# A change to a kernel

A Trainium2 kernel in Tile. Each change is traced through the code before it is run; then its result is given, and at the end why.

## The reference

~~~python
import numpy as np
import jax
import jax.numpy as jnp
def _softmax(x, axis=-1):
    return jax.nn.softmax(x, axis=axis)
def _gelu(x):
    return jax.nn.gelu(x, approximate=True)
def _silu(x):
    return jax.nn.silu(x)
def _sigmoid(x):
    return jax.nn.sigmoid(x)
def _layernorm(x, axis=-1, eps=1e-05):
    m = jnp.mean(x, axis=axis, keepdims=True)
    v = jnp.var(x, axis=axis, keepdims=True)
    return (x - m) / jnp.sqrt(v + eps)
def _scatter_add(tgt, idx, src, axis=0):
    return tgt.at[idx].add(src)
def _segment_sum(src, seg, n):
    return jax.ops.segment_sum(src, seg, n)
kernel_name = 'mk_gnn_preln_d2_gnn_r8_844b83'
def setup_inputs(seed: int=0):
    np.random.seed(seed)
    _w = jnp.asarray
    def _rec_inputs():
        import jax
        import jax.numpy as jnp
        _gk = jax.random.key(seed)
        x = -0.0002117 + 1 * jax.random.normal(jax.random.fold_in(_gk, 1), (6250, 512), jnp.float32)
        src = jax.random.randint(jax.random.fold_in(_gk, 2), (100000,), 0, 6250, jnp.int32)
        dst = jnp.minimum((6250 * jax.random.uniform(jax.random.fold_in(_gk, 3), (100000,)) ** 2.0).astype(jnp.int32), 49999)
        _o = jnp.argsort(dst, stable=True)
        src = src[_o]
        dst = dst[_o]
        edge_attr_8 = jax.random.uniform(jax.random.fold_in(_gk, 13), (100000, 8), jnp.float32, 0.0, 1)
        return (x, src, dst, edge_attr_8)
    x, src, dst, edge_attr_8 = _rec_inputs()
    def _L0_gnn_setup():
        import jax, jax.numpy as jnp
        import numpy as np
        N = 6250
        E = 100000
        IN_DIM = 512
        OUT_DIM = 64
        NUM_HEADS = 8
        NEG_SLOPE = 0.2
        key = jax.random.key(seed)
        ks = jax.random.split(key, 8)
        feat = jax.random.normal(ks[0], (N, IN_DIM), dtype=jnp.float32)
        dist = jax.random.uniform(ks[1], (E, NUM_HEADS), dtype=jnp.float32)
        src = jax.random.randint(ks[2], (E,), 0, N, dtype=jnp.int32)
        dst = jax.random.randint(ks[3], (E,), 0, N, dtype=jnp.int32)
        W = jax.random.normal(ks[4], (NUM_HEADS * OUT_DIM, IN_DIM), dtype=jnp.float32) / np.sqrt(IN_DIM)
        b = jax.random.normal(ks[5], (NUM_HEADS * OUT_DIM,), dtype=jnp.float32) * 0.01
        w_att_src = jax.random.normal(ks[6], (NUM_HEADS, OUT_DIM), dtype=jnp.float32)
        w_att_dst = jax.random.normal(ks[7], (NUM_HEADS, OUT_DIM), dtype=jnp.float32)
        return {'feat': feat, 'dist': dist, 'src': src, 'dst': dst, 'W': W, 'b': b, 'w_att_src': w_att_src, 'w_att_dst': w_att_dst}
    _L0_gnn_all = _L0_gnn_setup()
    _L0_gnn_in = {k: v for k, v in _L0_gnn_all.items() if k in ('W', 'b', 'w_att_src', 'w_att_dst')}
    del _L0_gnn_all
    def _L1_gnn_setup():
        import jax, jax.numpy as jnp
        import numpy as np
        N_NODES = 1250
        N_EDGES = 20000
        IN_DIM = 512
        OUT_DIM = 512
        LN_EPS = 1e-05
        key = jax.random.key(seed)
        k_x, k_src, k_ws, k_wn = jax.random.split(key, 4)
        x = jax.random.normal(k_x, (N_NODES, IN_DIM), dtype=jnp.float32)
        edge_src = jax.random.randint(k_src, (N_EDGES,), 0, N_NODES, dtype=jnp.int32)
        edge_dst = jnp.repeat(jnp.arange(N_NODES, dtype=jnp.int32), N_EDGES // N_NODES)
        deg = jnp.full((N_NODES,), float(N_EDGES // N_NODES), dtype=jnp.float32)
        scale = 1.0 / np.sqrt(IN_DIM)
        W_self = jax.random.normal(k_ws, (OUT_DIM, IN_DIM), dtype=jnp.float32) * scale
        W_neigh = jax.random.normal(k_wn, (OUT_DIM, IN_DIM), dtype=jnp.float32) * scale
        bias = jnp.zeros((OUT_DIM,), dtype=jnp.float32)
        gamma = jnp.ones((OUT_DIM,), dtype=jnp.float32)
        beta = jnp.zeros((OUT_DIM,), dtype=jnp.float32)
        return {'x': x, 'edge_src': edge_src, 'edge_dst': edge_dst, 'deg': deg, 'W_self': W_self, 'W_neigh': W_neigh, 'bias': bias, 'gamma': gamma, 'beta': beta}
    _L1_gnn_all = _L1_gnn_setup()
    _L1_gnn_in = {k: v for k, v in _L1_gnn_all.items() if k in ('W_self', 'W_neigh', 'bias', 'gamma', 'beta')}
    del _L1_gnn_all
    return {'x': x, 'src': src, 'dst': dst, 'edge_attr_8': edge_attr_8, 'L0_gnn_W': _L0_gnn_in['W'], 'L0_gnn_b': _L0_gnn_in['b'], 'L0_gnn_w_att_src': _L0_gnn_in['w_att_src'], 'L0_gnn_w_att_dst': _L0_gnn_in['w_att_dst'], 'L1_gnn_W_self': _L1_gnn_in['W_self'], 'L1_gnn_W_neigh': _L1_gnn_in['W_neigh'], 'L1_gnn_bias': _L1_gnn_in['bias'], 'L1_gnn_gamma': _L1_gnn_in['gamma'], 'L1_gnn_beta': _L1_gnn_in['beta']}
def reference(x, src, dst, edge_attr_8, L0_gnn_W, L0_gnn_b, L0_gnn_w_att_src, L0_gnn_w_att_dst, L1_gnn_W_self, L1_gnn_W_neigh, L1_gnn_bias, L1_gnn_gamma, L1_gnn_beta):
    import jax
    import jax.numpy as jnp
    def _L0_gnn_ref(feat, dist, src, dst, W, b, w_att_src, w_att_dst):
        import jax, jax.numpy as jnp
        import numpy as np
        N = 6250
        E = 100000
        IN_DIM = 512
        OUT_DIM = 64
        NUM_HEADS = 8
        NEG_SLOPE = 0.2
        h = jax.nn.leaky_relu(feat @ W.T + b, negative_slope=NEG_SLOPE)
        h = h.reshape(N, NUM_HEADS, OUT_DIM)
        e_src = jnp.sum(h * w_att_src, axis=-1)
        e_dst = jnp.sum(h * w_att_dst, axis=-1)
        e = jax.nn.leaky_relu(e_src[src] + e_dst[dst], negative_slope=NEG_SLOPE)
        m = jax.ops.segment_max(e, dst, num_segments=N)
        ex = jnp.exp(e - m[dst])
        s = jax.ops.segment_sum(ex, dst, num_segments=N)
        a = ex / s[dst] * dist
        msg = h[src] * a[:, :, None]
        out = jax.ops.segment_sum(msg, dst, num_segments=N)
        return out.reshape(N, NUM_HEADS * OUT_DIM)
    def _L1_gnn_ref(x, edge_src, edge_dst, deg, W_self, W_neigh, bias, gamma, beta):
        import jax, jax.numpy as jnp
        import numpy as np
        N_NODES = 1250
        N_EDGES = 20000
        IN_DIM = 512
        OUT_DIM = 512
        LN_EPS = 1e-05
        n = x.shape[0]
        h_self = jnp.einsum('nd,od->no', x, W_self)
        neigh_sum = jax.ops.segment_sum(x[edge_src], edge_dst, num_segments=n)
        neigh_mean = neigh_sum / jnp.maximum(deg, 1.0)[:, None]
        h_neigh = jnp.einsum('nd,od->no', neigh_mean, W_neigh)
        h = h_self + h_neigh + bias
        mu = jnp.mean(h, axis=-1, keepdims=True)
        var = jnp.mean(jnp.square(h - mu), axis=-1, keepdims=True)
        h = (h - mu) * jax.lax.rsqrt(var + LN_EPS)
        return h * gamma + beta
    deg = jnp.maximum(jax.ops.segment_sum(jnp.ones(dst.shape, jnp.float32), dst, num_segments=6250), 1.0)
    h = jnp.maximum(_layernorm(x, axis=-1), 0.0)
    x = x + _L0_gnn_ref(h, edge_attr_8, src, dst, L0_gnn_W, L0_gnn_b, L0_gnn_w_att_src, L0_gnn_w_att_dst)
    h = jnp.maximum(_layernorm(x, axis=-1), 0.0)
    x = x + _L1_gnn_ref(h, src, dst, deg, L1_gnn_W_self, L1_gnn_W_neigh, L1_gnn_bias, L1_gnn_gamma, L1_gnn_beta)
    return x
_drawn_inputs = setup_inputs
def setup_inputs(seed=0):
    import zlib
    import numpy as np
    out = dict(_drawn_inputs(seed))
    spreads = {'L1_gnn_bias': (0.0, 0.1), 'L1_gnn_gamma': (1.0, 0.2), 'L1_gnn_beta': (0.0, 0.1)}
    factors = {'L0_gnn_b': 8.0}
    for name, (base, spread) in spreads.items():
        noise = np.random.default_rng([zlib.crc32(name.encode()), seed]).standard_normal(out[name].shape)
        drawn = base * np.exp(spread * noise) if base else spread * noise
        out[name] = jnp.asarray(drawn.astype(out[name].dtype))
    for name, factor in factors.items():
        out[name] = (out[name] * factor).astype(out[name].dtype)
    return out
~~~

## The kernel

This version passes the check below. Parts that the changes do not touch are left out, as marked.

~~~python
from contextlib import ExitStack
import concourse.bass as bass
import concourse.tile as tile
from concourse import mybir
from concourse.bass import ds
from concourse._compat import with_exitstack
FT = mybir.dt.float32
FR = mybir.dt.float32r
I32 = mybir.dt.int32
AF = mybir.ActivationFunctionType
OP = mybir.AluOpType
AX = mybir.AxisListType
N, D, E, H = 6250, 512, 100000, 8
NT = 49
NP = 57 * 128
SPARE = 49
NQ = 4
NL = 196
ES = NL * 128
T = 3
NW = 66
M = 64
LA = 2
NB = 4
KR = 9
PADE = E + 25440
PADROW = NP - 1
S0, SA_, SB = 9, 6, 7
SLOT = {S0 + SB * a + b: a * SA_ + b for a in range(10) for b in range(SA_) if S0 + SB * a + b < NW}
TS = 6
LATES = 7
# ... lines 32 to 37 stand in the diff
EPS = 1e-5
@with_exitstack
def gnn_kernel(ctx, tc, x, srcp, dstp, attrp, wt0, b0, wsrc, wdst, wts, wtn, bias1, gamma1, beta1, out):
    nc = tc.nc
    V, A, G, S, P = nc.vector, nc.scalar, nc.gpsimd, nc.sync, nc.tensor
    order = ExitStack()
    order.enter_context(tc.manual_schedule())
    def dram(name, shape, dt=FT):
# ... lines 46 to 54 stand in the diff
    ps = ctx.enter_context(tc.tile_pool(name="ps", bufs=1, space=bass.MemoryType.PSUM))
    def bank(tag, bufs=1):
        if tag == "m":
            m_[0] ^= 1
            tag, bufs = ("b", "f")[m_[0]], 1
        return ps.tile([128, 512], FT, name="ps_" + tag, tag=tag, bufs=bufs)
    w_ = [0]
# ... lines 62 to 67 left out
    wp = pro.enter_context(tc.tile_pool(name="wp", bufs=1))
    A.preload_act_table_set("natural_log_exp_and_others")
    jp = wp.tile([128, 128], I32, name="jp")
    G.iota(jp, pattern=[[1, 128]], base=0, channel_multiplier=-1)
# ... lines 72 to 74 left out
    G.iota(iota, pattern=[[1, 256]], base=0, channel_multiplier=0, allow_small_or_imprecise_dtypes=True)
# ... lines 76 to 87 left out
    for i in range(2):
        t_ = con.tile([128, H + 1], FT, name=f"rhsf{i}")
        V.tensor_copy(t_, diag)
        rhsf.append(t_)
    exs = []
    for i in range(2):
        t_ = con.tile([128, T, NQ, H + 1], FT, name=f"ex{i}")
        V.memset(t_, 1.0)
        exs.append(t_)
    edb = []
    for i in range(6):
        t_ = con.tile([128, NQ * H], FT, name=f"edb{i}")
        G.memset(t_, 0.0)
        edb.append(t_)
    slc = con.tile([128, NS + 1, 12], FT, name="slc")
    pcol = con.tile([128, 1], FT, name="pcol")
    V.tensor_scalar(pcol, jp[:, 0:1], -1.0, None, op0=OP.mult)
    def pad_rows():
# ... lines 106 to 117 stand in the diff
        b2 = tmp.tile([128, D], FT, name="tmp_b")[0:2]
        eng.dma_start(b2, bass.AP(tensor=src.tensor, offset=src.offset, ap=[[0, 2], [1, D]]))
        return b2
    def split_rows(keep, tmp, b2, name, eng=V):
        hi = tmp.tile([128, D], FR, name="tmp_hi")[0:2]
        eng.tensor_copy(hi, b2)
        lo = tmp.tile([128, D], FT, name="tmp_lo")[0:2]
        eng.tensor_tensor(out=lo, in0=b2, in1=hi.bitcast(FT), op=OP.subtract)
        eng.tensor_scalar(b2, hi.bitcast(FT), ident[0:2, 0:1], None, op0=OP.mult)
        rows = keep.tile([2, D], FR, name=name + "_rows")
        eng.tensor_scalar(lo, lo, ident[0:2, 1:2], None, op0=OP.mult)
        eng.tensor_tensor(out=rows, in0=lo, in1=b2, op=OP.add)
        return rows
    def load_weight(tmp, w, name, eng=A):
        raw = tmp.tile([128, 4, D], FT, name=name + "_raw", bufs=1)
# ... lines 133 to 135 left out
    def split_weight(keep, raw, name, engs=(V, V, V, V)):
        hi = keep.tile([128, 4, D], FR, name=name + "_whi")
        lo = keep.tile([128, 4, D], FR, name=name + "_wlo")
        for k in range(4):
            A.activation(hi[:, k], raw[:, k], AF.Copy)
            engs[k].tensor_tensor(out=lo[:, k], in0=raw[:, k], in1=hi[:, k].bitcast(FT), op=OP.subtract)
        return hi, lo
    def rstd_of(pool, var, width, name, dest=None, n=None):
# ... lines 144 to 147 left out
        A.activation(y, v, AF.Ln)
        A.activation(y, y, AF.Exp, scale=-0.5)
# ... lines 150 to 172 left out
    dpool = pro.enter_context(tc.tile_pool(name="dpool", bufs=2))
    tmp = pro.enter_context(tc.tile_pool(name="tmp", bufs=1))
    sizes = [1, 3, 3, 2] + [5] * 8
    first = [sum(sizes[:g]) for g in range(len(sizes))]
    where = [(g, i) for g, n in enumerate(sizes) for i in range(n)]
    xg, mvg, rsg, nbg = {}, {}, {}, {}
    SPLIT = 2
    def load_x(g):
        n, t0 = sizes[g], first[g]
        xg[g] = dpool.tile([128, 5, D], FT, name="xg", bufs=4)
        S.dma_start(xg[g][:, 0:n], x[t0 * 128:(t0 + n) * 128].rearrange("(t p) d -> p t d", p=128))
# ... lines 184 to 189 left out
    for i, w in enumerate((wsrc, wdst)):
        S.dma_start(watt[:, i], bass.AP(tensor=w.tensor, offset=w.offset, ap=[[0, 128], [1, D]]))
    load_x(3)
    ip = pro.enter_context(tc.tile_pool(name="ip", bufs=1))
    bqi = ip.tile([128, 3], I32, name="bqi")
    S.dma_start(bqi, bass.AP(tensor=dstp.tensor, offset=dstp.offset + 1 + E // 4, ap=[[0, 128], [E // 4, 3]]),
# ... lines 196 to 208 left out
    def i_convert():
        A.activation(dnf, dn, AF.Copy)
        yield
        A.activation(dpf, dp, AF.Copy)
# ... lines 213 to 240 left out
    def i_load():
        for q in range(NQ):
            sreg[q] = 0 if q == 0 else S.value_load(sint[0:1, q:q + 1], min_val=0, max_val=E)
            for t_, src, o in ((sn, srcp, 0), (dnn, dstp, 1), (dpp, dstp, 0)):
                S.dma_start(t_[:, q], src[ds(sreg[q] + o, ES)].rearrange("(f p e) -> p f e", p=98, e=128))
# ... lines 246 to 250 left out
    def attr_load(c):
        nt = min(CH * T, NL - c * CH * T)
        AN[c] = attrs[0:NQ * CH * T]
        for q in range(NQ):
            S.dma_start(attrs[q * nt:(q + 1) * nt, :],
                        attrp[ds(sreg[q] + c * CH * T * 128, nt * 128), :].rearrange("(t e) h -> t (e h)", e=128))
# ... lines 257 to 262 left out
    def i_float():
        for a_, b_ in ((dnnf, dnn), (snf, sn), (dppf, dpp)):
            for q in range(0, NQ, 2):
                A.activation(a_[:, q:q + 2], b_[:, q:q + 2], AF.Copy)
                yield
    dstt = ip.tile([128, NQ, NL], FT, name="dstt")
    def i_turn(srcs, dest, f):
# ... lines 270 to 273 left out
        A.activation(dest[:, :, f * 98:f * 98 + 98], pv, AF.Copy)
        yield
    def i_pen():
        pen = ip.tile([98, NQ, 2, 128], FT, name="pen_n")
        G.tensor_tensor(out=pen, in0=dnnf, in1=dppf, op=OP.subtract)
        yield
        yield
        G.tensor_scalar(pen, pen, 0.0, -BIG, op0=OP.is_gt, op1=OP.mult)
# ... lines 282 to 289 stand in the diff
    br = ip.tile([1, NQ, NW], FT, name="br")
    bmx = ip.tile([1, NQ], FT, name="bmx")
    bbs = ip.tile([128, NQ, NW], FT, name="bbs")
    dfb = ip.tile([128, NQ, NW], FT, name="dfb")
    def i_base():
        V.tensor_copy(dfr, dstt[0:1, :, 0:NL:T])
        V.tensor_scalar(bmx, bhi[0:1, :], -float(M), 0.0, op0=OP.add, op1=OP.max)
        V.tensor_tensor(out=br, in0=dfr, in1=bmx.unsqueeze(2).to_broadcast([1, NQ, NW]), op=OP.min)
# ... lines 298 to 305 left out
    def i_spread():
        for row, dest in ((br, bbs), (dfr, dfb)):
            p = bank("z")
            pv = p[:, 0:NQ * NW]
            P.matmul(pv, ones[0:1, :], row.rearrange("p q w -> p (q w)"), start=True, stop=True)
# ... lines 311 to 313 left out
    def i_rel():
        w = NW - 1
        for q in range(NQ):
            p_, q2 = divmod(q, 2)
            G.tensor_tensor(out=dsr[:, 0:w, p_, :, q2], in0=dstt[:, q, 0:w * T].rearrange("p (w j) -> p w j", j=T),
                            in1=bbs[:, q, 0:w].unsqueeze(2).to_broadcast([128, w, T]), op=OP.subtract)
            G.tensor_tensor(out=dsr[:, w, p_, 0:1, q2], in0=dstt[:, q, w * T:w * T + 1], in1=bbs[:, q, w:w + 1],
                            op=OP.subtract)
            yield
    def i_shift():
        for q in range(NQ):
            p_, q2 = divmod(q, 2)
            r = slice(64 * q2, 64 * q2 + 64)
# ... lines 327 to 332 left out
        for q in range(NQ):
            V.tensor_tensor(out=rf, in0=dfb[:, q, 1:KR], in1=bbs[:, q, 0:KR - 1], op=OP.subtract)
            V.tensor_scalar(rm, rf, float(M - 1), qm[:, q:q + 1], op0=OP.is_le, op1=OP.mult)
            V.scalar_tensor_tensor(rf, rf, float(M * q + 1), rm, op0=OP.add, op1=OP.mult)
# ... lines 337 to 342 left out
    def i_slot1():
        G.iota(sl_at, pattern=[[SB, 10], [1, SA_]], base=S0, channel_multiplier=0, allow_small_or_imprecise_dtypes=True)
        G.iota(spare, pattern=[[0, 16], [1, 8]], base=SPARE, channel_multiplier=0, allow_small_or_imprecise_dtypes=True)
# ... lines 346 to 380 left out
    def i_slot2():
        p = bank("s")
        P.transpose(p[0:R, 0:R], sl["key"].to_broadcast([R, R]), ident[0:R, 0:R])
# ... lines 384 to 400 left out
    def i_slot3():
        p = bank("s")
        P.transpose(p[0:R, 0:R], sl["u"].to_broadcast([R, R]), ident[0:R, 0:R])
# ... lines 404 to 426 left out
    def i_flag():
# ... lines 428 to 435 left out
        V.tensor_tensor(out=wn, in0=wn, in1=b1.unsqueeze(2).to_broadcast([1, NQ, NW]), op=OP.min)
# ... lines 437 to 439 left out
        V.tensor_scalar(f[:, 1:2], f[:, 1:2], float(M - 1), None, op0=OP.is_gt)
# ... lines 441 to 443 left out
        V.tensor_scalar(f[:, 2:3], f[:, 2:3], float(M), None, op0=OP.is_lt)
# ... lines 445 to 451 left out
        V.tensor_scalar(f[:, 3:4], f[:, 3:4], float(ES), None, op0=OP.is_gt)
        V.tensor_scalar(f[:, 4:5], sl["tm"][0:1, NT - 1:NT], float(NS), None, op0=OP.is_ge)
        yield
        e1 = dstt[0:1, :, KR * T + LA:(NW - 1) * T:T]
        V.tensor_tensor(out=wn[:, :, 0:n], in0=e1, in1=b1.unsqueeze(2).to_broadcast([1, NQ, n]), op=OP.is_le)
# ... lines 457 to 472 left out
        for f in range(2):
            yield from i_turn(snf, idx, f)
        for f in (i_pen, i_attr, i_rel, i_shift, i_slot1, i_slot2, i_slot3, i_flag):
            yield from f()
    def by_act(t):
        return sizes[where[t][0]] == 5 and where[t][1] >= SPLIT
    def stats(t):
# ... lines 480 to 485 stand in the diff
            junk = dpool.tile([128, D], FT, name="junk_a", bufs=1)
            A.activation(junk, xg[g][:, i], AF.Copy, scale=-1.0 / D, accum_out=av[:, i, 0:1])
            A.activation(junk, xg[g][:, i], AF.Square, bias=av[:, i, 0:1], accum_out=av[:, i, 1:2])
        else:
            s6 = dpool.tile([128, 6], FT, name="s6")
            V.bn_stats(s6, xg[g][:, i])
            V.bn_aggr(mv[:, i], s6)
        if i == n - 1:
            work.append(scales(g))
    def scales(g):
        mv, av, n = mvg[g][0], mvg.pop(g)[-1], sizes[g]
        if by_act(first[g] + n - 1):
# ... lines 498 to 508 left out
    def norm(t):
        g, i = where[t]
        st["hn", t] = hn = dpool.tile([128, D], FT, name="hn")
        A.activation(hn, xg[g][:, i], AF.Identity, scale=rsg[g][:, i:i + 1], bias=nbg[g][:, i:i + 1])
    def turn(t):
# ... lines 514 to 517 left out
        hi = dpool.tile([128, 4, 128], FR, name="hi", bufs=4)
        A.activation(hi.rearrange("p k n -> p (k n)"), pt, AF.Relu)
        lo = dpool.tile([128, 4, 128], FR, name="lo", bufs=4)
# ... lines 521 to 530 left out
    def mult(t):
        pm = st.pop(("pm", t))
        raw = dpool.tile([128, D], FT, name="raw")
        A.activation(raw, pm, AF.Copy)
        hr = dpool.tile([128, RW + H], FT, name="hr", bufs=5)
        V.scalar_tensor_tensor(hr[:, 0:D], raw, 0.2, raw, op0=OP.mult, op1=OP.max)
        pr = dpool.tile([128, 2, D], FT, name="pr", bufs=3)
        (G if t < NT - 2 else V).tensor_tensor(out=pr, in0=hr[:, None, 0:D].to_broadcast([128, 2, D]), in1=watt, op=OP.mult)
        st["pr", t] = (pr, hr)
    def heads(t):
# ... lines 541 to 543 left out
        S.dma_start(ed_d[t * 128:(t + 1) * 128, :], hr[:, RW:RW + H])
# ... lines 545 to 576 left out
    for t in range(NT):
# ... lines 578 to 593 left out
        for _ in range(3 if t == 0 else 2):
            if seen < min(NT, t + LEAD) and where[seen][0] in xg:
# ... lines 596 to 611 left out
    c_iota, c_kj, c_aa, c_rec = cb[:, 0:M], cb[:, M:M + 128], cb[:, 192:384], cb[:, 384:384 + H + 1]
    V.tensor_copy(c_iota, iota[:, 0:M])
    V.tensor_copy(c_kj, kj)
    kp = ctx.enter_context(tc.tile_pool(name="kp", bufs=1))
    keep = kp.tile([128, LATES + 1, D], FT, name="keep")
    lay0 = ExitStack()
    gp = lay0.enter_context(tc.tile_pool(name="gp", bufs=1))
    penb = [gp.tile([NQ * H, T * 128 + 1], FT, name=f"penb{i}") for i in range(4)]
    gbuf = gp.tile([128, NB, NQ, T, RW], FT, name="gbuf")
    lp = lay0.enter_context(tc.tile_pool(name="lp", bufs=2))
    GT, ES_, OHs, OHTs, PEN, AT, ZP, E_, PB, ET, MF, MR, NX, EX, AA, WS, WC, CS, FP, FD, RS, F9, SA, AP_ = ({} for _ in range(24))
# ... lines 623 to 625 left out
    def base(k, q):
        k -= k % GRP[q]
        if (k, q) not in breg:
            breg[k, q] = S.value_load(btab[0:1, q, k:k + 1], min_val=0, max_val=N - M)
        return breg[k, q]
    def gather(k):
# ... lines 632 to 635 left out
        for q, j in tiles:
            c = k * T + j
            G.indirect_dma_start(out=g_[:, q, j, :], out_offset=None, in_=h0_d,
                                 in_offset=bass.IndirectOffsetOnAxis(ap=idx[:, q, c:c + 1], axis=0))
# ... lines 640 to 653 left out
    def attr_copy(k, h):
        if h in AP_:
            pv = AP_.pop(h)
            A.activation(AT[k // CH + 1][:, h:h + 4, 0:pv.shape[2]], pv, AF.Copy)
    def ed_tile(k, p):
        return edb[k // GRP[1] % 3 if p == 0 else 3 + k % 3]
    def load_edges(k):
        n = njof(k) * 128
        for p in range(2):
            if p == 0 and k % GRP[1]:
# ... lines 664 to 672 stand in the diff
        if nj == T:
            V.tensor_tensor(out=oh.rearrange("p a j b n -> p (a j b) n"),
                            in0=c_iota[:, None, :].to_broadcast([128, 4 * T, M]),
                            in1=dsr[:, k].rearrange("p a j b -> p (a j b)").unsqueeze(2).to_broadcast([128, 4 * T, M]),
                            op=OP.is_equal)
        else:
            for p in range(2):
                V.tensor_tensor(out=oh[:, p, 0], in0=c_iota[:, None, :].to_broadcast([128, 2, M]),
                                in1=dsr[:, k, p, 0, :].unsqueeze(2).to_broadcast([128, 2, M]), op=OP.is_equal)
    def carry_sel(k, dt=FT):
        CS[k] = cs = lp.tile([128, 2, 128], dt, name="cs")
        V.tensor_tensor(out=cs, in0=c_kj[:, None, :].to_broadcast([128, 2, 128]),
                        in1=shp[:, :, k:k + 1].to_broadcast([128, 2, 128]), op=OP.is_equal)
# ... lines 686 to 691 left out
    def front_copy(k, p):
        n = njof(k) * 128
        A.activation(OHTs[k][:, p, 0:n], FP.pop((k, p))[:, 0:n], AF.Copy)
# ... lines 695 to 705 left out
    def soft_pick(k):
        nj = njof(k)
        ES_[k] = es = lp.tile([128, T, NQ * H], FT, name="es")
        A.activation(es[:, 0:nj].rearrange("p j (q h) -> p j q h", q=NQ),
                     GT[k][:, :, 0:nj, D:RW].rearrange("p q j h -> p j q h"), AF.Copy)
    def soft_copy(k):
        n = njof(k) * 128
        E_[k] = e = lp.tile([NQ * H, T * 128], FT, name="e")
        A.activation(e[:, 0:n], ZP[k][0:NQ * H, 0:n], AF.Copy)
# ... lines 715 to 719 left out
    def max_ahead(k):
        n = min(LA, njof(k)) * 128
        NX[k] = nx = lp.tile([NQ * H, LA * 128], FT, name="nx", bufs=1)
# ... lines 723 to 738 left out
    def soft_back(k):
        ET[k] = t_ = lp.tile([128, 2, T * NQ * H], FT, name="et")
        w = njof(k) * NQ * H
        A.activation(t_[:, :, 0:w], PB[k][:, 0:2 * T * NQ * H].rearrange("p (i w) -> p i w", i=2)[:, :, 0:w], AF.Copy)
# ... lines 743 to 751 left out
    def soft_exp(k):
# ... lines 753 to 755 left out
        A.activation(ex[:, 0:nj, :, 0:H], e[:, 0:nj], AF.Exp)
# ... lines 757 to 774 left out
    def fac_exp(k):
        A.activation(FD[k][:, 3:4], FD[k][:, 2:3], AF.Exp)
    def fac_rows(k):
        RS[k] = rs = lp.tile([NQ * H, 256], FT, name="rsel", bufs=1)
# ... lines 779 to 786 left out
                     skip_group_check=True)
    def fac_rest(k):
        F9[k] = f9 = lp.tile([128, 2, H + 2], FT, name="f9")
        V.tensor_scalar(f9[:, :, H + 1], FP[k][:, :, H], -1.0, 1.0, op0=OP.mult, op1=OP.add)
    def fac_all(k):
        f9 = F9[k]
        V.tensor_tensor(out=f9[:, :, 0:H + 1], in0=FP.pop(k), in1=f9[:, :, H + 1:H + 2].to_broadcast([128, 2, H + 1]),
# ... lines 794 to 800 stand in the diff
                        in1=f9[:, :, 0:H].unsqueeze(3).to_broadcast([128, 2, H, D // H]), op=OP.mult)
        V.tensor_tensor(out=wc[:, :, D:AW], in0=ws[:, :, D:AW], in1=f9[:, :, 0:H + 1], op=OP.mult)
    BK, SV, A2 = {}, {}, {}
    IDLE = (NW - 3, NW - 2)
    def message(k, p, i):
        if i < njof(k) - (njof(k) == T and not (p and k in IDLE)):
            eng = G if p and i and k in IDLE else V
            q = slice(2 * p, 2 * p + 2)
            x4 = GT[k][:, q, i, 0:D].rearrange("p b (h d) -> p b h d", h=H)
            eng.tensor_tensor(out=x4, in0=x4, in1=(AA if eng is V else A2)[k][:, i, q].unsqueeze(3).to_broadcast([128, 2, H, D // H]),
                              op=OP.mult)
    def message_part(k):
        if njof(k) == T:
            x3 = GT[k][:, 0, T - 1, 0:D // 2].rearrange("p (h d) -> p h d", d=D // H)
            V.tensor_tensor(out=x3, in0=x3, in1=AA[k][:, T - 1, 0, 0:H // 2].unsqueeze(2).to_broadcast([128, H // 2, D // H]),
                            op=OP.mult)
    def message_act(k, p, i):
# ... lines 818 to 820 left out
        elif njof(k) == T:
            q2, h0 = divmod(4 * i, H)
            for h in range(h0, h0 + 4):
                x_ = GT[k][:, 2 * p + q2, T - 1, h * 64:h * 64 + 64]
                A.activation(x_, x_, AF.Copy, scale=A2[k][:, T - 1, 2 * p + q2, h:h + 1])
    def add_up(k, p, j):
# ... lines 827 to 834 left out
        for q2 in range(2):
            r = slice(64 * q2, 64 * q2 + 64)
            P.matmul(w[r, :], oh[:, p, j, q2], g_[:, 2 * p + q2, j, 0:D], start=(j == 0), stop=False, skip_group_check=True)
        for q2 in range(2):
            r = slice(64 * q2, 64 * q2 + 64)
            P.matmul(sv[r, p], oh[:, p, j, q2], ex[:, j, 2 * p + q2], start=(j == 0 and p == 0), stop=False,
                     skip_group_check=True)
    def finish(k, p):
        w, sv = BK.pop(p), SV[k]
        if k:
            c = WC[k] if k < KR else WS[k - 1]
            P.matmul(w, CS[k][:, p], c[:, p, 0:D], start=False, stop=True, skip_group_check=True)
            P.matmul(sv[:, p], CS[k][:, p], c[:, p, D:AW], start=False, stop=True, skip_group_check=True)
# ... lines 848 to 850 left out
    def evac(k, p):
        w, sv = BK.pop((k, p)), SV[k]
        if p == 0:
            WS[k] = lp.tile([128, 2, AW], FT, name="ws")
        A.activation(WS[k][:, p, 0:D], w, AF.Copy)
        if p:
            A.activation(WS[k][:, :, D:AW], sv, AF.Copy)
            for d_ in (OHs, EX, AA, A2, SV, WC, CS):
# ... lines 859 to 861 left out
    def store(k, p, acc, width):
        for q2 in range(2):
            q = 2 * p + q2
            if k % GRP[q] == GRP[q] - 1 or k == NW - 1:
                i_ = S.dma_start(acc[ds(base(k, q), M), :], WS[k][64 * q2:64 * q2 + 64, p, 0:width])
                for qq in range(q):
                    if (k, qq) in acc_st:
                        tc.declare_no_dep(i_.ins, acc_st[k, qq].ins, reason="rows of another stream")
                acc_st[k, q] = i_
                S.nop()
            if k + 5 < NW:
                base(k + 5, q)
    late0, late1, DONE = [], [], []
    def apart(i_, s, others):
        if s in LATE:
            for o in others:
                tc.declare_no_dep(i_.ins, o.ins, reason="rows of another slot")
            others.append(i_)
            S.nop()
# ... lines 881 to 891 stand in the diff
        if engs[0] is V:
            rec = c_rec[:, 0:H]
            V.tensor_copy(rec, slc[:, s, 0:H])
        engs[0].tensor_tensor(out=sa3, in0=sa3, in1=rec.unsqueeze(2).to_broadcast([128, H, D // H]), op=OP.mult)
        yield
        engs[1].tensor_tensor(out=sx, in0=sx, in1=sa[:, 0:D], op=OP.add)
        yield
    def slot_run(s, engs=(V, V)):
        r, sa, sx = SA.pop(s)
        V.tensor_scalar(slc[:, s, 0:H + 1], sa[:, D:AW], 1.0, None, op0=OP.max)
        yield
        V.reciprocal(slc[:, s, 0:H + 1], slc[:, s, 0:H + 1])
        yield
        yield from residual(s, sa, sx, engs)
        s6 = lp.tile([128, 6], FT, name="s6_0")
        V.bn_stats(s6, sx)
        yield
        mv = lp.tile([128, 2], FT, name="mv_0")
        V.bn_aggr(mv, s6)
        yield
# ... lines 912 to 922 stand in the diff
        base(0, q)
    for k in range(NB - 1):
        gather(k)
    def when(k, f, *a):
        if 0 <= k < NW:
            f(k, *a)
    def later(f, end=NW):
        return lambda k, *a: f(k, *a) if 0 < k < end else None
    def evac1(k):
        evac(k, 1)
        for p in range(2):
            store(k, p, acc0_d, AW)
# ... lines 935 to 939 left out
    LATE = list(range(NS - LATES, NS))
    STEPS = dict(
        FT0=(3, front_turn, 0), FT0c=(3, front_copy, 0), FT1=(2, front_turn, 1), FT1c=(2, front_copy, 1),
        FD=(2, front_dst), EC=(2, soft_pick), SS=(2, soft_src), EZ=(2, soft_copy), SCF=(2, max_before), NX=(2, max_ahead),
# ... lines 944 to 958 left out
    def late_x(i):
        ROW[LATE[i]] = r = S.value_load(tab[0:1, LATE[i]:LATE[i] + 1], min_val=0, max_val=NP - 128)
        S.dma_start(keep[:, i], x[ds(r, 128), :])
    last = none()
    ROW = {}
    for k in range(-4, NW + 1):
        sl_ = slot_run(slot(k - 3)) if slot(k - 3) is not None and slot(k - 3) not in LATE else none()
        c, kk = divmod(k, CH)
        when(k + 4, load_edges)
        if slot(k - 2) is not None and slot(k - 2) not in LATE:
# ... lines 969 to 981 left out
        if NW - 6 < k <= NW - 2:
            for i in range(2 * (k - NW + 5), min(2 * (k - NW + 6), LATES)):
# ... lines 984 to 987 left out
    late_sa = gbuf[:, (NW - 4) % NB].rearrange("p q j r -> p (q j r)")[:, 0:LATES * AW].rearrange("p (i c) -> p i c", c=AW)
    for i, s_ in enumerate(LATE):
        S.dma_start(late_sa[:, i], acc0_d[ds(ROW[s_], 128), :])
    run(last)
    for r, hs in DONE:
        S.dma_start(h1_d[ds(r, 128), :], hs)
    DONE.clear()
    lmv = lp.tile([128, LATES, 2], FT, name="lmv", bufs=1)
    LHALF = (range(0, 4), range(4, LATES))
    def late_part(i):
        return slc[:, LATE[i[0]]:LATE[i[-1]] + 1]
    def late_ones(i):
        c = late_part(i)[:, :, 0:H + 1]
        V.tensor_scalar(c, late_sa[:, i[0]:i[-1] + 1, D:AW], 1.0, None, op0=OP.max)
        V.reciprocal(c, c)
    def late_mult(i):
        sa = late_sa[:, i]
        if i % 3 == 2:
            for h in range(H):
                c = slice(h * 64, h * 64 + 64)
                A.activation(sa[:, c], sa[:, c], AF.Copy, scale=slc[:, LATE[i], h:h + 1])
        else:
            step(residual(LATE[i], sa, keep[:, i], (G, G)))
    def late_add(i):
        (V if i in (0, 1, 3, 6) else G).tensor_tensor(out=keep[:, i], in0=keep[:, i], in1=late_sa[:, i, 0:D], op=OP.add)
    def late_stats(i):
        s6 = lp.tile([128, 6], FT, name="s6_0")
        V.bn_stats(s6, keep[:, i])
        V.bn_aggr(lmv[:, i], s6)
    def late_scales(i):
        c, mv = late_part(i), lmv[:, i[0]:i[-1] + 1]
        yield from rstd_of(lp, mv[:, :, 1], LATES, "lt", c[:, :, 9], n=len(i))
        V.scalar_tensor_tensor(c[:, :, 10], mv[:, :, 0], -1.0, c[:, :, 9], op0=OP.mult, op1=OP.mult)
    def late_relu(i):
        sa, c = late_sa[:, i], slc[:, LATE[i]]
        A.activation(sa[:, 0:D], keep[:, i], AF.Relu, scale=c[:, 9:10], bias=c[:, 10:11])
        apart(S.dma_start(h1_d[ds(ROW[LATE[i]], 128), :], sa[:, 0:D]), LATE[i], late0)
# ... lines 1025 to 1058 left out
    def gather1(k):
        for p in range(2):
            GT[k, p] = g_ = g1.tile([128, 2, T, D], FT, name="g")
            for q2 in range(2):
                for j in range(njof(k)):
                    c = k * T + j
                    G.indirect_dma_start(out=g_[:, q2, j, :], out_offset=None, in_=h1_d[0:NT * 128, :],
                                         in_offset=bass.IndirectOffsetOnAxis(ap=idx[:, 2 * p + q2, c:c + 1], axis=0))
    lay1 = ExitStack()
    wp1 = ctx.enter_context(tc.tile_pool(name="wp1", bufs=1))
    g1 = lay1.enter_context(tc.tile_pool(name="gp1", bufs=5))
    own1 = wp1.tile([128, LATES, D], FT, name="own1")
    small = lay1.enter_context(tc.tile_pool(name="small1", bufs=5))
    with tc.tile_pool(name="raw1", bufs=1) as tmp:
# ... lines 1073 to 1075 left out
        for i, v in enumerate((gamma1, beta1)):
            S.dma_start(gb[:, i], bass.AP(tensor=v.tensor, offset=v.offset, ap=[[0, 128], [1, D]]))
# ... lines 1078 to 1082 left out
    lp = lay1.enter_context(tc.tile_pool(name="lp1", bufs=2))
    WS.clear()
    HL = {}
    def add_up1(k, p, j):
# ... lines 1087 to 1090 left out
        for q2 in range(2):
            P.matmul(BK[p][64 * q2:64 * q2 + 64, :], OHs[k][:, p, j, q2], GT[k, p][:, q2, j, :], start=(j == 0),
                     stop=False, skip_group_check=True)
    def finish1(k, p):
# ... lines 1095 to 1100 left out
        A.activation(WS[k][:, p], w, AF.Copy)
# ... lines 1102 to 1105 left out
            WS.pop(k - 2, None)
    def carry_split(k, p):
        hi = lp.tile([128, D], FR, name=f"chi{p}", bufs=1)
        lo = lp.tile([128, D], FR, name=f"clo{p}", bufs=1)
        V.tensor_copy(hi, WS[k][:, p])
        V.tensor_tensor(out=lo, in0=WS[k][:, p], in1=hi.bitcast(FT), op=OP.subtract)
        HL[k, p] = (hi, lo)
# ... lines 1113 to 1127 stand in the diff
        n = s - LATE[0]
        return own1[:, n] if n >= 0 else keep[:, LATES] if n == -1 else attrs[:, (n + 3) * D:(n + 4) * D]
    def own_run(s):
        r, hs = SA.pop(s)
        hi, lo = parts_of(0)
        turned(hs, "t", hi, lo)
        yield
# ... lines 1135 to 1139 left out
        A.activation(own, pm, AF.Copy)
        yield
    def parts_of(i):
        return [lp.tile([128, 4, 128], FR, name=f"{n_}{i}", bufs=1) for n_ in ("hi", "lo")]
    def turned(src, tag, hi, lo):
        pt = bank(tag)
        for k in range(4):
            P.transpose(pt[:, k * 128:k * 128 + 128], src[:, k * 128:k * 128 + 128], ident)
        A.activation(hi.rearrange("p k n -> p (k n)"), pt, AF.Copy)
# ... lines 1149 to 1169 stand in the diff
            A.activation(sa, sa, AF.Copy, scale=slc[:, s, 8:9])
    def slot1_run(s):
        r, hs, sx, sa = SA.pop(s)
        parts = []
        for i, (src, tag) in enumerate(((hs, "t"), (sa, "z"))):
            if src is not None:
                parts.append(parts_of(i))
# ... lines 1177 to 1187 left out
        if s in OWN:
            o = lp.tile([128, D], FT, name="o1")
            V.scalar_tensor_tensor(o, pm, slc[:, s, 8:9], OWN[s], op0=OP.mult, op1=OP.add)
# ... lines 1191 to 1202 left out
        A.activation(o, pm, AF.Identity, scale=y, bias=nb)
        eng = G if LATE[0] - 2 <= s < LATE[0] else V
        eng.tensor_tensor(out=sx, in0=sx, in1=gb[:, 1], op=OP.add)
        yield
        eng.tensor_tensor(out=o, in0=o, in1=gb[:, 0], op=OP.mult)
        eng.tensor_tensor(out=o, in0=o, in1=sx, op=OP.add)
        DONE.append((r, o))
        yield
    def put_out():
        for r, o in DONE:
            S.dma_start(out[ds(r, 128), :], o)
        DONE.clear()
    NLATE = len(LATE)
# ... lines 1216 to 1222 left out
    def late_sums(i):
        s = LATE[i]
        r = S.value_load(tab[0:1, s:s + 1], min_val=0, max_val=NP - 128)
        y, sx = piece(), keep[:, i]
        S.dma_start(y, acc1_d[ds(r, 128), :])
        LT[i] = dict(s=s, r=r, y=y, sx=sx)
    def late_beta(i):
        G.tensor_tensor(out=LT[i]["sx"], in0=LT[i]["sx"], in1=gb[:, 1], op=OP.add)
    def late_turn(i):
# ... lines 1232 to 1236 left out
        A.activation(v["hi"].rearrange("p k n -> p (k n)"), pt, AF.Copy)
# ... lines 1238 to 1245 left out
    def late_stats(i):
# ... lines 1247 to 1249 left out
        V.scalar_tensor_tensor(v["y"], v["pm"], slc[:, v["s"], 8:9], OWN[v["s"]], op0=OP.mult, op1=OP.add)
# ... lines 1251 to 1273 left out
    def late_norm(i):
        v = LT[i]
        A.activation(v["y"], v["y"], AF.Identity, scale=v["rs"], bias=v["nb"])
    def late_end(i):
        v = LT.pop(i)
        (V if i == NLATE - 1 else G).tensor_tensor(out=v["y"], in0=v["y"], in1=gb[:, 0], op=OP.mult)
        (V if i > 2 else G).tensor_tensor(out=v["y"], in0=v["y"], in1=v["sx"], op=OP.add)
        apart(S.dma_start(out[ds(v["r"], 128), :], v["y"]), v["s"], late1)
# ... lines 1282 to 1285 left out
    for k in range(5):
        for q in range(NQ):
            base(k, q)
    def at(w, f):
        if slot(w) is not None:
            return f(slot(w))
        return none()
    free = [k for k in range(1, NW) if slot(k - 2) is None]
    own_at = dict(zip(free, [*LATE, *range(NS - LATES - 3, NS - LATES)]))
    def early(w, f):
        return at(w, f) if slot(w) not in LATE else none()
    last = none()
# ... lines 1298 to 1307 stand in the diff
        when(k, add_up1, 0, 1)
        step(last)
        step(sl_)
        when(k, add_up1, 0, 2)
        step(last)
        when(k, finish1, 0)
        when(k, store, 0, acc1_d, D)
# ... lines 1315 to 1329 left out
        when(k, store, 1, acc1_d, D)
        when(k, carry_split, 1)
        when(k + 1, carry_sel, FR)
        run(last)
        put_out()
        if k < NW - 2:
            step(sl_)
        early(k - 1, slot1_mean)
        run(pre)
        last = sl_
# ... lines 1340 to 1346 stand in the diff
            add_up1(k, p, j)
        finish1(k, p)
        store(k, p, acc1_d, D)
    for i in range(NLATE):
        late_sums(i)
    step(last)
    step(sl_)
# ... lines 1354 to 1374 left out
        while step(a) or step(b):
            step(b)
        late(late_end, i - 4)
    lay1.close()
    order.close()
    lp = ctx.enter_context(tc.tile_pool(name="lp2", bufs=2))
    fv = nc.values_load(flag[0:1, 0:1], min_val=0, max_val=1)
# ... lines 1382 to 1394 stand in the diff
                                 in_offset=bass.IndirectOffsetOnAxis(ap=ix, axis=0))
        def put(table, ix, src):
            G.indirect_dma_start(out=table, out_offset=bass.IndirectOffsetOnAxis(ap=ix, axis=0), in_=src, in_offset=None)
        def ends(r):
            ix = lp.tile([128, 2], I32, name="gix")
            S.dma_start(ix[:, 0:1], srcp[ds(r, 128)].rearrange("(p o) -> p o", o=1), allow_slow_non_contiguous=True)
            S.dma_start(ix[:, 1:2], dstp[ds(r + 1, 128)].rearrange("(p o) -> p o", o=1), allow_slow_non_contiguous=True)
            V.tensor_scalar(ix[:, 1:2], ix[:, 1:2], NT * 128 - 1, None, op0=OP.min)
            df = lp.tile([128, 1], FT, name="gdf")
            V.tensor_copy(df, ix[:, 1:2])
            pt = bank("t")
            P.transpose(pt[:, 0:128], df.to_broadcast([128, 128]), ident)
            eq = lp.tile([128, 128], FT, name="geq")
            V.tensor_scalar(eq, pt[:, 0:128], df, None, op0=OP.is_equal)
            return ix, eq
        def logit(ix):
            hg = lp.tile([128, RW], FT, name="ghg")
            fetch(hg, h0_d, ix[:, 0:1])
            e = lp.tile([128, H], FT, name="ge")
            fetch(e, ed_d, ix[:, 1:2])
            V.tensor_tensor(out=e, in0=e, in1=hg[:, D:RW], op=OP.add)
            V.scalar_tensor_tensor(e, e, 0.2, e, op0=OP.mult, op1=OP.max)
            return hg, e
        def add_rows(acc, ix, eq, src, width):
            cur = lp.tile([128, AW], FT, name="gcur")
            fetch(cur[:, 0:width], acc, ix[:, 1:2])
            w = bank("w", 2)
            P.matmul(w, eq, src[:, 0:D], start=True, stop=True)
            V.tensor_tensor(out=cur[:, 0:D], in0=cur[:, 0:D], in1=w, op=OP.add)
            if width > D:
                w2 = bank("s")
                P.matmul(w2[:, 0:width - D], eq, src[:, D:width], start=True, stop=True)
                V.tensor_tensor(out=cur[:, D:width], in0=cur[:, D:width], in1=w2[:, 0:width - D], op=OP.add)
            put(acc, ix[:, 1:2], cur[:, 0:width])
        with tc.For_i(0, NE * 128, 128) as r:
            ix, eq = ends(r)
            hg, e = logit(ix)
            pen = lp.tile([128, 128], FT, name="gpen")
            V.tensor_scalar(pen, eq, BIG, -BIG, op0=OP.mult, op1=OP.add)
            mh = lp.tile([128, H], FT, name="gmh")
            et = lp.tile([128, 128], FT, name="get")
            for h in range(H):
                pz = bank("z")
                P.transpose(pz[:, 0:128], e[:, h:h + 1].to_broadcast([128, 128]), ident)
                V.tensor_tensor(out=et, in0=pz[:, 0:128], in1=pen, op=OP.add)
                V.tensor_reduce(mh[:, h:h + 1], et, axis=AX.X, op=OP.max)
            mc = lp.tile([128, H], FT, name="gmc")
            fetch(mc, mx_d, ix[:, 1:2])
            V.tensor_tensor(out=mc, in0=mc, in1=mh, op=OP.max)
            put(mx_d, ix[:, 1:2], mc)
        with tc.For_i(0, NE * 128, 128) as r:
            ix, eq = ends(r)
            hg, e = logit(ix)
            mc = lp.tile([128, H], FT, name="gmc")
            fetch(mc, mx_d, ix[:, 1:2])
            V.tensor_tensor(out=e, in0=e, in1=mc, op=OP.subtract)
            ms_ = lp.tile([128, AW], FT, name="gms")
            A.activation(ms_[:, D:D + H], e, AF.Exp)
            V.memset(ms_[:, D + H:AW], 1.0)
            ga = lp.tile([128, H], FT, name="gat")
            S.dma_start(ga, attrp[ds(r, 128), :])
            V.tensor_tensor(out=ga, in0=ga, in1=ms_[:, D:D + H], op=OP.mult)
# ... lines 1457 to 1477 stand in the diff
_INS = ["x", "srcp", "dstp", "attrp", "wt0", "b0", "wsrc", "wdst", "wts", "wtn", "bias1", "gamma1", "beta1"]
def layout(x, src, dst, edge_attr_8, L0_gnn_W, L0_gnn_b, L0_gnn_w_att_src, L0_gnn_w_att_dst, L1_gnn_W_self,
           L1_gnn_W_neigh, L1_gnn_bias, L1_gnn_gamma, L1_gnn_beta):
    import numpy as np
    c = np.ascontiguousarray
    src, dst = np.asarray(src), np.asarray(dst)
    return dict(
        x=np.pad(np.asarray(x), ((0, NP - N), (0, 0))),
# ... lines 1486 to 1491 left out
def kernel(**inputs):
# ... lines 1493 to 1498 left out
    out = nc.dram_tensor("out", (NP, D), FT, kind="ExternalOutput").ap()
# ... lines 1500 to 1503 left out
~~~

## The check

Each version is built for the chip and then run in the instruction-level simulator with its race detector on. The run must end, and the outputs must be finite and agree with the reference within bounds. A version can fail by a data race, a semaphore race, a deadlock, NaN or inf, wrong values, a read of memory that it has not written, or a refusal by the build. The simulator fills memory that was never written with NaN and refuses most reads of bytes that still belong to an earlier tile. Tile gives a tile its slot at its first write; tiles of one tag take their slots in the order in which the code first writes them, while other ready work may be reordered; a deadlock over slots is found when the kernel is built.

## Change 1, to the kernel above

~~~diff
--- before.py
+++ after.py
@@ -32,6 +32,7 @@
 NS = len(SLOT) + TS
 RW = 520
 AW = 521
+XO, SO, RA = 521, 1033, 1545
 GRP = (4, 2, 1, 1)
 CH = 10
 BIG = 1.0e38
@@ -46,9 +47,9 @@
         return nc.dram_tensor(name, shape, dt, kind="Internal").ap()
     h0_d = dram("h0_d", [NT * 128, RW])
     ed_d = dram("ed_d", [NT * 128, H])
-    pen_d = dram("pen_d", [NQ * H, ES + 128])
-    acc0_d = dram("acc0_d", [NP, AW])
-    acc1_d = dram("acc1_d", [NP, D])
+    pen_d = dram("pen_d", [NQ, ES + 128])
+    acc_d = dram("acc_d", [NP, RA])
+    acc0_d, x_d, acc1_d = acc_d[:, 0:AW], acc_d[:, XO:XO + D], acc_d[:, SO:SO + D]
     h1_d = dram("h1_d", [NP, D])
     con = ctx.enter_context(tc.tile_pool(name="con", bufs=1))
     m_ = [0]
@@ -106,12 +107,12 @@
         zrow = wp.tile([128, D + 16], FT, name="zrow")
         G.memset(zrow, 0.0)
         a, n = divmod(NP - N, 128)
-        for acc, w in ((acc0_d, AW), (acc1_d, D)):
+        for acc, w in ((acc0_d, AW), (x_d, D), (acc1_d, D)):
             for i in range(a):
                 S.dma_start(acc[N + i * 128:N + i * 128 + 128, :], zrow[:, 0:w])
                 yield
             S.dma_start(acc[N + a * 128:NP, :], zrow[:n, 0:w])
-        S.dma_start(pen_d[:, ES:ES + 128], zrow[0:NQ * H, 0:128])
+        S.dma_start(pen_d[:, ES:ES + 128], zrow[0:NQ, 0:128])
     ones2 = con.tile([2, 128], FR, name="ones2")
     V.tensor_copy(ones2, ones[0:2, :])
     def load_rows(tmp, src, eng=A):
@@ -282,8 +283,7 @@
         yield
         for q in range(NQ):
             for f in range(2):
-                S.dma_start(pen_d[q * H:q * H + H, f * ES // 2:(f + 1) * ES // 2].rearrange("h (p e) -> p h e", e=128),
-                            pen[:, q, None, f].to_broadcast([98, H, 128]))
+                S.dma_start(pen_d[q, f * ES // 2:(f + 1) * ES // 2].rearrange("(p e) -> p e", e=128), pen[:, q, f])
             yield
         yield
     dfr = ip.tile([1, NQ, NW], FT, name="dfr")
@@ -480,6 +480,8 @@
         g, i = where[t]
         n = sizes[g]
         if i == 0:
+            r = slice(first[g] * 128, (first[g] + n) * 128)
+            S.dma_start(x_d[r].rearrange("(t p) d -> p t d", p=128), xg[g][:, 0:n])
             mvg[g] = [dpool.tile([128, 5, 2], FT, name=n_) for n_ in ("mv", "av")[0:1 + (n == 5)]]
         mv, av = mvg[g][0], mvg[g][-1]
         if by_act(t):
@@ -664,9 +666,12 @@
                 continue
             eb = ed_tile(k, p)
             for q2 in range(2):
-                S.dma_start(eb[64 * q2:64 * q2 + 64, (2 * p + q2) * H:(2 * p + q2 + 1) * H], ed_d[ds(base(k, 2 * p + q2), M), :])
+                for a, b in ((0, M - 3), (M - 3, M)):
+                    S.dma_start(eb[64 * q2 + a:64 * q2 + b, (2 * p + q2) * H:(2 * p + q2 + 1) * H],
+                                ed_d[ds(base(k, 2 * p + q2) + a, b - a), :])
         PEN[k] = pn = penb[k % 4]
-        S.dma_start(pn[:, 0:n + 1], pen_d[:, k * T * 128:k * T * 128 + n + 1])
+        row = pen_d[:, k * T * 128:k * T * 128 + n + 1]
+        S.dma_start(pn[:, 0:n + 1], bass.AP(tensor=row.tensor, offset=row.offset, ap=[row.ap[0], [0, H], row.ap[1]]))
     def onehot(k, bufs=5):
         nj = njof(k)
         OHs[k] = oh = lp.tile([128, 2, T, 2, M], FT, name="oh", bufs=bufs)
@@ -794,7 +799,7 @@
                         op=OP.add)
     def rescale(k):
         f9 = F9.pop(k)
-        WC[k] = wc = lp.tile([128, 2, AW], FT, name="wc", bufs=1)
+        WC[k] = wc = lp.tile([128, 2 * AW], FT, name="sa0", bufs=3).rearrange("p (a c) -> p a c", a=2)
         ws = WS[k - 1]
         V.tensor_tensor(out=wc[:, :, 0:D].rearrange("p a (h d) -> p a h d", h=H),
                         in0=ws[:, :, 0:D].rearrange("p a (h d) -> p a h d", h=H),
@@ -881,11 +886,9 @@
     def slot_load(s, r=None):
         if r is None:
             r = S.value_load(tab[0:1, s:s + 1], min_val=0, max_val=NP - 128)
-        sa = lp.tile([128, AW], FT, name="sa0")
-        S.dma_start(sa, acc0_d[ds(r, 128), :])
-        sx = lp.tile([128, D], FT, name="sx", bufs=3) if s + 1 != LATE[0] else keep[:, LATES]
-        S.dma_start(sx, x[ds(r, 128), :])
-        SA[s] = (r, sa, sx)
+        sa = lp.tile([128, 2 * AW], FT, name="sa0", bufs=3)[:, 0:SO]
+        S.dma_start(sa, acc_d[ds(r, 128), 0:SO])
+        SA[s] = (r, sa, sa[:, XO:SO])
     def residual(s, sa, sx, engs=(V, V)):
         sa3 = sa[:, 0:D].rearrange("p (h d) -> p h d", h=H)
         rec = slc[:, s, 0:H]
@@ -912,11 +915,12 @@
         y = yield from rstd_of(lp, mv[:, 1:2], 1, "s0", slc[:, s, 9:10])
         V.scalar_tensor_tensor(slc[:, s, 10:11], mv[:, 0:1], -1.0, y, op0=OP.mult, op1=OP.mult)
         yield
-        A.activation(sx, sx, AF.Relu, scale=y, bias=slc[:, s, 10:11])
+        hs = sx if s + 1 != LATE[0] else keep[:, LATES]
+        A.activation(hs, sx, AF.Relu, scale=y, bias=slc[:, s, 10:11])
         if s + 1 == LATE[0]:
-            DONE.append((r, sx))
+            DONE.append((r, hs))
         else:
-            S.dma_start(h1_d[ds(r, 128), :], sx)
+            S.dma_start(h1_d[ds(r, 128), :], hs)
     def none():
         return iter(())
     for q in range(NQ):
@@ -1113,15 +1117,13 @@
     def slot1_load(s, r=None):
         if r is None:
             r = S.value_load(tab[0:1, s:s + 1], min_val=0, max_val=NP - 128)
-        s0 = lp.tile([128, D], FT, name="s0_1")
-        S.dma_start(s0, acc0_d[ds(r, 128), 0:D])
-        sx = lp.tile([128, D], FT, name="sx1", bufs=4)
-        S.dma_start(sx, x[ds(r, 128), :])
-        SA[s] = (r, s0, sx)
+        sr = lp.tile([128, RA], FT, name="sr", bufs=3)
+        S.dma_start(sr, acc_d[ds(r, 128), :])
+        SA[s] = (r, sr[:, 0:D], sr[:, XO:XO + D], sr[:, SO:SO + D])
     OWN = {}
     def own_load(s):
         r = S.value_load(tab[0:1, s:s + 1], min_val=0, max_val=NP - 128)
-        hs = lp.tile([128, D], FT, name="hs")
+        hs = lp.tile([128, RA], FT, name="sr", bufs=3)[:, 0:D]
         S.dma_start(hs, h1_d[ds(r, 128), :])
         SA[s] = (r, hs)
     def own_place(s):
@@ -1149,21 +1151,16 @@
         V.tensor_tensor(out=lo.rearrange("p k n -> p (k n)"), in0=pt, in1=hi.rearrange("p k n -> p (k n)").bitcast(FT),
                         op=OP.subtract)
     def slot1_pre(s):
-        r, s0, sx = SA.pop(s)
+        r, s0, sx, sa = SA.pop(s)
         yield from residual(s, s0, sx)
         if s in OWN:
-            SA[s] = (r, None, sx)
+            SA[s] = (r, None, sx, sa)
             yield
             return
-        hs = lp.tile([128, D], FT, name="hs")
+        hs = s0
         A.activation(hs, sx, AF.Relu, scale=slc[:, s, 9:10], bias=slc[:, s, 10:11])
-        SA[s] = (r, hs, sx)
-        yield
-    def slot1_sums(s):
-        r, hs, sx = SA.pop(s)
-        sa = lp.tile([128, D], FT, name="sa")
-        S.dma_start(sa, acc1_d[ds(r, 128), :])
         SA[s] = (r, hs, sx, sa)
+        yield
     def slot1_mean(s):
         sa = SA[s][3]
         if s not in OWN:
@@ -1298,10 +1295,9 @@
     for k in range(-1, NW - 1):
         if k + 1 in own_at:
             own_load(own_at[k + 1])
-        early(k - 1, slot1_sums)
-        early(k, slot1_load)
+        early(k - 1, slot1_load)
         sl_ = own_run(own_at[k]) if k in own_at else early(k - 2, slot1_run)
-        pre = early(k, slot1_pre)
+        pre = early(k - 1, slot1_pre)
         when(k, add_up1, 0, 0)
         step(last)
         step(sl_)
@@ -1340,7 +1336,6 @@
         if k >= 0:
             when(k + 3, gather1)
     k = NW - 1
-    early(k - 1, slot1_sums)
     sl_ = early(k - 2, slot1_run)
     for p in range(2):
         for j in range(T):
@@ -1382,13 +1377,15 @@
     with tc.If(fv > 0):
         NE = -(-E // 128)
         mx_d = dram("mx_d", [NT * 128, H])
+        all0_d = dram("all0_d", [NP, AW])
+        all1_d = dram("all1_d", [NP, D])
         rows = lp.tile([128, AW], FT, name="grow", bufs=1)
         V.memset(rows, 0.0)
         low = lp.tile([128, H], FT, name="glow", bufs=1)
         V.memset(low, -BIG)
         with tc.For_i(0, NT * 128, 128) as r:
-            S.dma_start(acc0_d[ds(r, 128), :], rows)
-            S.dma_start(acc1_d[ds(r, 128), :], rows[:, 0:D])
+            S.dma_start(all0_d[ds(r, 128), :], rows)
+            S.dma_start(all1_d[ds(r, 128), :], rows[:, 0:D])
             S.dma_start(mx_d[ds(r, 128), :], low)
         def fetch(dest, table, ix):
             G.indirect_dma_start(out=dest, out_offset=None, in_=table,
@@ -1457,21 +1454,22 @@
             V.tensor_tensor(out=ms_[:, 0:D].rearrange("p (h d) -> p h d", h=H),
                             in0=hg[:, 0:D].rearrange("p (h d) -> p h d", h=H),
                             in1=ga.unsqueeze(2).to_broadcast([128, H, D // H]), op=OP.mult)
-            add_rows(acc0_d, ix, eq, ms_, AW)
+            add_rows(all0_d, ix, eq, ms_, AW)
         with tc.For_i(0, NT * 128, 128) as r:
+            S.dma_start(acc0_d[ds(r, 128), :], all0_d[ds(r, 128), :])
             slot_load(NS, r)
             run(slot_run(NS))
         with tc.For_i(0, NE * 128, 128) as r:
             ix, eq = ends(r)
             hg = lp.tile([128, D], FT, name="ghh")
             fetch(hg, h1_d, ix[:, 0:1])
-            add_rows(acc1_d, ix, eq, hg, D)
+            add_rows(all1_d, ix, eq, hg, D)
         with tc.For_i(0, NT * 128, 128) as r:
+            S.dma_start(acc1_d[ds(r, 128), :], all1_d[ds(r, 128), :])
             slot_load(NS, r)
             run(slot_run(NS))
             slot1_load(NS, r)
             run(slot1_pre(NS))
-            slot1_sums(NS)
             slot1_mean(NS)
             run(slot1_run(NS))
             put_out()
~~~

### Trace

1. Hunks in order.
   - Constants: `XO, SO, RA = 521, 1033, 1545`.
   - DRAM: one `acc_d [NP, RA]` with column views `acc0_d`, `x_d`, `acc1_d`; `pen_d` shrinks to `[NQ, ES+128]`.
   - `pad_rows`: zeros `x_d` too, and 4 rows of `pen_d`.
   - `i_pen`: one row per stream.
   - `stats`: copies `xg` to `x_d`.
   - `load_edges`: splits the `ed_d` read into 61 + 3 rows and broadcasts `pen_d` over H.
   - `rescale`: tag `wc` becomes `sa0`, bufs 3.
   - `slot_load`: one DMA of 1033 columns.
   - `slot_run`: slot 47 writes its result into `keep[:, LATES]`.
   - `slot1_load`, `own_load`: tag `sr`, bufs 3.
   - `slot1_pre` reuses `s0` as `hs`; `slot1_sums` goes; the window loop moves load and pre to `k - 1`.
   - Fallback: `all0_d`, `all1_d`.

2. Columns. 0..520 hold acc0 (D + 9), 521..1032 hold x (512), 1033..1544 hold acc1 (512). `sa[:, XO:SO]` and `sr[:, SO:SO + D]` are 512 wide, and `sa[:, D:AW]` is still the nine sums. Starts such as 521·4 bytes are fp32 aligned. The widths agree.

3. Who writes `x_d` before the first read? `stats` with `i == 0` writes `n` tiles from `first[g]*128`. `sizes` sums to 1+3+3+2+40 = 49, so rows 0..6271 are covered. `pad_rows` covers 6250..7295: 1046 = 8·128 + 22. Rows 6250..6271 are written twice, both times with zeros, since `layout` pads `x`; both are ordinary accesses to one tensor, ordered by the framework. `slot_load` reads at most row NP-1. Covered, provided the generator is run to its end; its driver is in left-out lines.

4. Does the extra DMA upset the `xg` ring of 4? It is emitted at the group's first statistics, after that group's load and before `norm`, which reads the same tile. It adds one reader that waits on the load. A later `load_x` on the sync queue waits for readers already in the code before it, so no cycle forms.

5. `pen_d`. ES = 25088, half is 12544 = 98·128. Destination `"(p e) -> p e"` is [98,128], and `pen[:, q, f]` of `[98, NQ, 2, 128]` is [98,128]. The tail `[:, ES:ES + 128]` takes 4 rows of zeros. The read AP is [[25216,4],[0,8],[1,n+1]], giving partition q·8 + h row q, as `penb` `[NQ * H, ...]` expects. For k = 0, n+1 = 385: 4·8·385 elements against 32·385. Ranks differ (3 against 2) with equal counts and equal traversal order. A repeated source is allowed by the Trainium skill's page on DMA, which restricts only repeated destinations. The skill does not state a rank rule, so this stays a build risk. It is also a raw AP over a written internal tensor, but it carries the same tensor handle.

6. `ed_d` split: rows base+0..60 and base+61..63 go to partitions 64·q2+0..60 and +61..63. The union is the old 64 rows. base ≤ N−M = 6186, so the last row is 6249 < 6272. The pieces are disjoint.

7. `wc` shares `sa0` with slot tiles. `finish` uses `WC[k]` only for k < KR = 9; the first slot is window 9, loaded as `slot(k - 2)` at k = 11. The two uses barely meet. Both AW halves are written by `rescale` before the matmul reads them. Bytes in this pool: 4168+6144+4168 = 14480 removed, 3·4168 = 12504 added.

8. `slot_run`: residual adds into `sx`, columns 521..1032, which do not overlap columns 0..520. For s = 47, `keep[:, LATES]` receives the activation and `DONE` sends it. The other slots send `sx` itself, and the DMA holds that `sa0` buffer until it completes. With three buffers and one load per window, the next claimant waits only on earlier emitted work.

9. Is the last slot loaded after the removal of `early(k - 1, slot1_sums)` behind the loop? SLOT keys are 9+7a+b with b < 6: 63 (a=7, b=5, slot 47), 64 would need b=6, and 65 is slot 48. There are 49 entries, so NS = 55 and LATE = 48..54. Window 64 has no slot. The loop ends at k = 64, which loads `slot(63)`, runs its mean and pre; then k = 65 calls `early(63, slot1_run)`. Nothing is skipped.

10. Is acc1 complete when `slot1_load` reads it? It stands at `k - 1`, where `slot1_sums` stood, after iteration k-1 emitted `store` of window k-1. The row read reaches three column ranges of `acc_d`, all written by tracked DMAs. `declare_no_dep` names only stores of other streams, so the read keeps its waits on the stores.

11. Order inside iteration k: load, then `slot1_mean`, then `run(pre)`. Mean reads `SA[s][3]`, now a 4-tuple from the load on. `slot1_pre` returns 4 items in both branches, and `slot1_run` unpacks 4. In `slot1_pre`, `hs = s0` is written after residual has added `s0` into `sx`; that write-after-read is tracked across Vector and Scalar.

12. `sr` ring: slot A is loaded at k, run at k+1, and finished by `run(last)` at k+2. Slot C's load at k+2 is the third buffer; the fourth comes at k+3, after A's last use was emitted. Own loads: `free` begins 1..10, ten entries for 7 + 3 slots, loaded at k = 0..9; `slot1_load` begins at k = 10. The own tile for 10 is read by `own_run` at k = 10, so at most three are live. Bytes: 4096+8192+4096+4096 = 20480 removed, 18540 added.

13. Fallback. `all0_d` and `all1_d` are zeroed for NT·128 rows, and indices are capped at NT·128−1. Each tile is copied into its columns before `slot_load` or `slot1_load`. After pre, `slot1_mean` finds four items. Scatters now use whole-row tensors. The tiles of this pool grow by 252 bytes.

14. Weighing: the buffers, lifetimes and values all trace through. The riskiest new access is the broadcast `pen_d` read, whose element counts and order match in `ap=[row.ap[0], [0, H], row.ap[1]]`; a shape check on rank would be the first failure. The moved full-row load is closed by standing where `slot1_sums` stood. The forecast is a pass.

Verdict before the run: it passes the check (chance of passing: 77 in 100).

### Result

The version passed the check. It also gave the right result on a Trainium2 chip.

## Why change 1 passed

A near version produced NaN or inf:

~~~text
NonfiniteError: acc_d has 896 nan elements, 0.6730769230769231%
~~~

From that version to this one:

~~~diff
--- before.py
+++ after.py
@@ -33,5 +33,5 @@
 RW = 520
 AW = 521
-XO, SO, RA = 528, 1040, 1552
+XO, SO, RA = 521, 1033, 1545
 GRP = (4, 2, 1, 1)
 CH = 10
~~~

The place where it could most easily break is the one wide read in `slot_load`: `S.dma_start(sa, acc_d[ds(r, 128), 0:SO])`. It takes every column below `SO`, so every one must have been written. The writes come through `acc0_d` (`0:AW`) and `x_d` (`XO:XO + D`), from `stats`, `pad_rows` and the window stores. With `XO, SO, RA = 521, 1033, 1545`, `XO` equals `AW`: columns 0 to 520 and 521 to 1032 meet without a gap.

The near version had `XO, SO, RA = 528, 1040, 1552`. Columns 521 to 527 then belong to no view and no printed line writes them. 7 columns by 128 rows give 896 elements. A read of 128 by 1040 holds 133120 elements, and 896 of them is 0.6730769 %, the message's figure. The width 1040 thus fits the `slot_load` read exactly, though the message does not name the instruction.

The deciding rule is the check's: memory never written holds NaN, and the message shows such a read being stopped. The printed code takes only `sa[:, 0:D]`, `sa[:, D:AW]` and `sa[:, XO:SO]` from that tile, so on a chip the gap would likely go unused (not run).

The trace in hindsight. Step 2 decided it: "0..520", "521..1032" and "1033..1544" leave no column out, and step 3 adds the rows of `x_d`. It checked widths and alignment, however, and never said that a gap would be read as NaN. Step 14 placed the main risk in the `pen_d` broadcast instead.

Step 10 is false in "`declare_no_dep` names only stores of other streams": `apart` also calls it, with `reason="rows of another slot"`, for late writes to `h1_d` and `out`. Neither is `acc_d`, so its conclusion stands.

The result settles the rank doubt of step 5: the build accepted the three-dimensional source. Steps 3, 4 and 7 lean on left-out loops for when the generators, `load_x` and `rescale` run.

To carry over. When separate DRAM tensors become column ranges of one row and a single DMA reads across them, check that the written ranges leave no gap inside the read; padding columns between them count as never written.
